# Decoder layer with causal attention, context similarity and ternary feed-forward

A Trainium2 kernel in raw Bass, and a series of changes to it. Each change is traced through the code, then its result is given.

The kernel runs five instruction streams: SP issues DMAs, PE the matmuls and transposes, ACT the activations and copies, DVE the vector work, and Pool the powers and cross-partition steps. Setup and the first turn square and total the attention weights and split them into high and low half-precision parts; setup also computes the first batch's projections from the raw weights. Each `turn` then handles attention and layer norm for one batch while projecting the next one, if there is one, and all but the last two turns work on feed-forward weight chunks, summing magnitudes in "sum" turns and cutting to ternary values in "cut" turns. A second loop of `turn2` bodies runs the feed-forward part. Explicit semaphore counts order the engines, including their reuse of SBUF buffers and PSUM banks.

## The inputs

The reference program's inputs, by name, type and shape:

~~~text
x: float32 [16, 128, 1024]
ctx_4096: float32 [16, 128, 1024]
L0_attn_w_q: float32 [1024, 1024]
L0_attn_w_k: float32 [1024, 1024]
L0_attn_w_v: float32 [1024, 1024]
L0_attn_w_out: float32 [1024, 1024]
L0_xattn_weight: float32 [128, 128, 3]
L0_ffn_w_gate: float32 [2752, 1024]
L0_ffn_w_up: float32 [2752, 1024]
L0_ffn_w_down: float32 [1024, 2752]
~~~

## The kernel

This version passes the check below. Parts that the changes do not touch are left out, as marked.

~~~python
from contextlib import ExitStack
import numpy as np
import concourse.bass as bass
from concourse import mybir
P = 128
B, S, D = 16, 128, 1024
H, HD = 16, 64
KT = D // P
I = 2752
IT = -(-I // P)
HALF = 512
WCH = 16
CW = D * I // WCH // P
SUMS, CUTS = 8, 6
PASS = 3 * WCH // SUMS
PITCH = 1032
MAGIC = 12582912.0
FIT = 2.0 ** 14
FOLD = 2.0 ** -21
GROW = 2.0 ** 10
EPS_LN, EPS_Q, EPS_COS = 1e-5, 1e-5, 1e-8
ALU = mybir.AluOpType
ACT = mybir.ActivationFunctionType
# ... lines 24 to 29 left out
AX_X = mybir.AxisListType.X
RADD = bass.bass_isa.ReduceOp.add
RMAX = bass.bass_isa.ReduceOp.max
CHUNKS = [(c * HALF, min(HALF, I - c * HALF)) for c in range(-(-I // HALF))]
SPLITS_ACT = [n for n in range(4 * KT) if n % 4 and not 2 * KT <= n < 3 * KT]
HT_USES = ((0, 6), (6, 12), (12, 17), (17, 22))
HQ_NEEDS = [-(-min(hi * P, I) * 4 // I) for _, hi in HT_USES]
def apart(eng):
    eng.nop(nofuse=True)
class Steps:
    def __init__(self, eng, sem):
        self.eng, self.sem, self.start, self.turn, self.n = eng, sem, 0, 0, 0
    def done(self, ins):
        ins.then_inc(self.sem, 1)
        self.n += 1
        return self.n
    def wait(self, n):
        self.eng.wait_ge(self.sem, self.start + self.turn + n)
    def loop(self, turn, per):
        self.start, self.turn, self.n, self.per = self.start + self.n, turn * per, 0, per
# ... lines 50 to 53 left out
DVE_TURN = {"sum": 19, "cut": 31}
POOL_TURN = {"sum": 5, "cut": 5}
DVE_TURN2 = 19
def decoder(nc, x, xT_in, ctx, wqT, wkT, wvT, woT, w_ffn, conv_w, cos, sin, causal, ident, out):
    x1_dram = nc.dram_tensor("x1_scratch", (B, S, D), F32, kind="Internal").ap()
    sim_dram = nc.dram_tensor("sim_scratch", (B, 3, PITCH), F32, kind="Internal").ap()
    tern_dram = nc.dram_tensor("ternary_scratch", (3 * WCH, P, CW), U8, kind="Internal").ap()
    with ExitStack() as stack:
        def sb(name, shape, dt):
            return stack.enter_context(nc.sbuf_tensor(name, shape, dt))
        def sem(name):
            return stack.enter_context(nc.semaphore(name))
        ps = stack.enter_context(nc.psum_tensor("ps", [P, 8, HALF], F32))
# ... lines 67 to 104 left out
        sinb = sb("sinb", [P, 2, HD // 2], F32)
        maskb = sb("maskb", [P, P], F32)
        x_in = sb("x_in", [P, D], F32)
        xT = sb("xT", [P, 2, KT, P], F16)
        xfit = sb("xfit", [P, 9], F32)
        scale0 = sb("scale0", [P, 3], F32)
        wo_raw = sb("wo_raw", [P, 2, D], F32)
        undo = sb("undo", [P, 3, 2], F32)
        rope_c = sb("rope_c", [P, HALF], F32)
        rope_s = sb("rope_s", [P, HALF], F32)
        q = sb("q", [P, D], F32)
        k = sb("k", [P, D], F32)
        v = sb("v", [P, D], F32)
# ... lines 118 to 235 left out
        def tr_pair(b, j):
            return b * 4 + j
        def pj_uses(n, j):
            return j // 2 if isinstance(n, int) and n == 0 else n * 4 + (j // 2 - 1)
        def pj_out(b):
            return 4 * B - 1 if isinstance(b, int) and b == B - 1 else b * 4 + 6
        def raw_w(n):
            return weights[:, n + 2] if n < 4 * KT - 2 else wo_raw[:, n - (4 * KT - 2)]
        idle_tern = tern[:].rearrange("p a n -> p (a n)")
        squares = idle_tern.bitcast(BF16)[:, 0:D]
        ones = idle_tern.bitcast(F32)[:, D // 2:D // 2 + P]
        def raw_wait(eng, n):
            m, t = (n - 2) // KT, (n - 2) % KT
            if n >= 2 and m < 3:
                if t == KT - 1:
                    eng.wait_ge(pj_full[1], m + 1)
                else:
                    eng.wait_ge(raw_used, (KT - 1) * m + t + 1)
        PJ, TR, SC, OB = 0, 2, 4, 6
        NORM = 7
        TH, AC = 4, 6
        def turns(eng, body, steps=None, between=None, per=None):
            for mode, lo, hi in (("sum", 0, PASS), ("cut", PASS, B - 2)):
                if between is not None and mode == "cut":
                    between()
                body(lo, mode, True, True)
# ... lines 262 to 271 left out
        def _(sp):
            for dst, src in ((idf[:], ident), (cosb[:], cos), (sinb[:], sin.rearrange("p (e i) -> p e i", e=2)),
                             (maskb[:], causal)):
                sp.dma_start(dst, src).then_inc(const_in, 16)
            sp.dma_start(v[:], xT_in[0]).then_inc(x0_loaded, 16)
            for m, w in enumerate((wqT, wkT, wvT, woT)):
                for h in range(KT // 2):
                    n = KT * m + 2 * h
                    sp.dma_start(weights[:, n + 2:n + 4] if n < 4 * KT - 2 else wo_raw[:], w.rearrange("(k p) n -> p k n", p=P)[:, 2 * h:2 * h + 2]) \
                        .then_inc(w_in[m][h], 16)
                if m == 0:
                    sp.dma_start(x_in[:], xT_in[1]).then_inc(x_loaded, 16)
            sp.wait_ge(set_up, 4)
            sp.dma_start(sim_dram[:, 0, 0:1], zrow[0:B], allow_slow_non_contiguous=True).then_inc(sims_stored, 16)
            def load_sims(n):
                for kk in range(3):
                    for row in range(3):
                        lo, hi = (-(-max(P * r - kk, 0) // 3) for r in (row, row + 1))
                        for at, to in ((lo, lo + 32), (lo + 32, hi)):
                            sp.dma_start(sims[kk][at:to], sim_dram[bass.ds(n, 1), row, 0:D].broadcast_to([to - at, D])) \
                                .then_inc(sims_loaded[kk], 16)
            def load_x1(n):
                sp.dma_start(x1p[:, 1:D + 1], x1_dram[bass.ds(n, 1)].rearrange("o s d -> s (o d)")).then_inc(x1_loaded, 16)
            def turn(b, mode, has_next, has_next2):
# ... lines 296 to 300 left out
                def w_store(c):
                    u = b - PASS
                    sp.wait_ge(wch_free[c % 2], wch_uses(b, mode, c) + 1)
                    apart(sp)
                    sp.dma_start(tern_dram[bass.ds(u * CUTS + c, 1)].rearrange("o p n -> p (o n)"), tern[:, c % 2].bitcast(U8)) \
                        .then_inc(tern_stored[c % 2], 16)
# ... lines 307 to 309 left out
                if has_next2:
                    sp.wait_ge(parts_ready, b + 2)
                    sp.dma_start(x_in[:], xT_in[bass.ds(b + 2, 1)].rearrange("o p n -> p (o n)")).then_inc(x_loaded, 16)
                sp.wait_ge(ctx_squared, b)
                sp.wait_ge(ctx_mult, b)
                row = ctx[bass.ds(b, 1)].rearrange("o (p j) c -> p (o j) c", j=8)
                sp.dma_start(ctx9[:, 0:8], row).then_inc(ctx_loaded, 16)
                sp.dma_start(ctx9[0:P - 1, 8:9], row[1:P, 0:1]).then_inc(ctx_loaded, 16)
                def residual_load():
                    sp.dma_start(xres, x[bass.ds(b, 1)].rearrange("o s d -> s (o d)")).then_inc(xres_loaded, 16)
                if not (isinstance(b, int) and b == 0):
                    sp.wait_ge(x1_stored, b * 16)
                residual_load()
                if not has_next:
                    for m, w8m in enumerate((gate8, up8)):
                        src = tern_dram[m * WCH:(m + 1) * WCH].rearrange("r p n -> (r p n)").rearrange("(k p n) -> p k n", p=P, n=I)
                        for t in (0, 4):
                            sp.dma_start(w8m[:, t:t + 4].bitcast(U8), src[:, t:t + 4]).then_inc(ffn_in, 16)
                    src = tern_dram[2 * WCH:3 * WCH].rearrange("r p n -> (r p n)").rearrange("(i n) -> i n", n=D)
# ... lines 329 to 333 left out
                if has_next and not has_next2:
                    for w in range(2):
                        sp.wait_ge(pj_full[w], pj_uses(B - 1, 5) + 1)
                        sp.wait_ge(tern_stored[w], 16 * 3 * WCH // 2)
                    load_x1(0)
# ... lines 339 to 344 left out
                        if mode == "cut":
                            w_store(c - 2)
                        w_load(c)
                    if mode == "cut":
                        w_store(CUTS - 2)
                        w_store(CUTS - 1)
                if not has_next:
                    sp.wait_ge(weighed, 3)
                    load_sims(1)
                    sp.wait_ge(pair_free[0], 1)
                    load_x1(1)
                sp.wait_ge(sims_ready, b + 1)
                for j, row in ((0, 1), (1, 2), (1, 0)):
                    off = 1 if row == 0 else 0
# ... lines 359 to 380 left out
        def _(pe):
            def transposes(pair, tiles, first_wait=None):
                for w in range(2):
                    pe.wait_ge(tr_free[w], pair)
                    for t in range(4):
                        ins = nc.tensor.transpose(ps[:, TR + w, t * P:(t + 1) * P], tiles[4 * w + t], idf[:])
                    ins.then_inc(tr_full[w], 1)
            def product(bank, partsT, weights, half, split=None):
                for t in range(KT):
                    if split is not None:
                        pe.wait_ge(w_split, split + t + 1)
                    for a, w in ((0, 0), (0, 1), (1, 0)):
                        ins = nc.tensor.matmul(ps[:, bank], partsT[:, a, t], weights[:, t, w, half * HALF:(half + 1) * HALF],
                                               start=(t == 0 and a + w == 0), stop=(t == KT - 1 and a == 1))
                return ins
            def qkv(n, j):
                m, half = ((0, 0), (1, 0), (0, 1), (1, 1), (2, 0), (2, 1))[j]
                if j == 0:
                    pe.wait_ge(parts_ready, n + 1)
                pe.wait_ge(pj_free[j % 2], pj_uses(n, j))
                product(PJ + j % 2, xT, w_parts[:, m], half).then_inc(pj_full[j % 2], 1)
            def conv(n, uses):
                if not (isinstance(uses, int) and uses == 0):
# ... lines 404 to 411 left out
            def xq_T(n, uses):
                pe.wait_ge(xq_ready, n + 1)
                if not (isinstance(uses, int) and uses == 0):
                    pe.wait_ge(pair_free[1], uses)
                bank = ps[:, 2].bitcast(BF16)
                for t in range(KT):
                    ins = nc.tensor.transpose(bank[:, t * P:(t + 1) * P], xq[:, t * P:(t + 1) * P], idb[:])
                ins.then_inc(pair_full[1], 1)
            def w_total(m):
                pe.wait_ge(w_squared, KT * (m + 1))
                nc.tensor.matmul(ps[:, NORM, KT * m:KT * (m + 1)], ones, wsq[:, m], start=True, stop=True) \
                    .then_inc(w_norm, 1)
            def first_qkv(m):
                at = (PJ, TR, PJ)[m]
                if m == 2:
                    for half in range(2):
                        pe.wait_ge(pj_free[half], 1)
                for t in range(KT):
                    if t % 2 == 0:
                        pe.wait_ge(w_in[m][t // 2], 16)
                    for half in range(2):
                        ins = nc.tensor.matmul(ps[:, at + half], v[:, t * P:(t + 1) * P],
                                               weights[:, KT * m + t + 2, half * HALF:(half + 1) * HALF],
                                               start=(t == 0), stop=(t == KT - 1))
                        if t == KT - 1:
                            ins.then_inc(pj_full[half], 1)
                    if t < KT - 1:
                        ins.then_inc(raw_used, 1)
                    if t == (KT - 1, KT - 2, KT - 3)[m]:
                        w_total(m)
            def turn(b, mode, has_next, has_next2):
                def proj(j):
                    if has_next:
                        qkv(b + 1, j)
                def qk_T(u):
                    pe.wait_ge(roped, 4 if isinstance(b, int) and b == 0 else b * 4 + (2 * u + 2))
                    transposes(tr_pair(b, u), [s[:, (4 * u + t) * P:(4 * u + t + 1) * P] for s in (q, k) for t in range(4)])
                def scores(u):
# ... lines 450 to 460 left out
                def pv(u):
                    for w in range(2):
                        pe.wait_ge(tr_free[w], tr_pair(b, 2 + u) + 1)
                    for c in range(2):
                        pe.wait_ge(pj_free[c], pj_uses(b, 4 + c) + 1)
                    pe.wait_ge(oT_ready, b * 2 + u)
                    for t in range(4):
                        for r in range(2):
                            h = 8 * u + 2 * t + r
                            ins = nc.tensor.matmul(ps[64 * r:64 * r + 64, OB + u, t * P:(t + 1) * P], v[:, h * HD:(h + 1) * HD],
                                                   probT[:, r, t], start=True, stop=True)
                    ins.then_inc(pv_full, 1)
# ... lines 473 to 490 left out
                proj(4)
                if isinstance(b, int) and b == 0:
                    pe.wait_ge(w_scale, 4)
                pv(1)
                proj(5)
                pe.wait_ge(oT_ready, b * 2 + 2)
                if not has_next:
                    pe.wait_ge(pair_free[0], 1)
                for c in range(2):
                    pe.wait_ge(pj_free[c], pj_out(b))
                    first = isinstance(b, int) and b == 0 and c == 0
                    product(PJ + c, oT, w_parts[:, 3], c, 3 * KT if first else None).then_inc(pj_full[c], 1)
                    if c == 0 and not has_next:
                        xq_T(0, 0)
            pe.wait_ge(set_up, 1)
            pe.wait_ge(x0_loaded, 16)
            for m in range(3):
                first_qkv(m)
            pe.wait_ge(const_in, 64)
            turns(pe, turn)
            def turn2(i, has_next):
# ... lines 512 to 536 left out
                for t in range(IT):
                    if t in (0, 12):
                        for w in range(2):
                            pe.wait_ge(trh_free[w], i * 2 + (1 if t == 0 else 2))
                        apart(pe)
                    if t == 19 and has_next:
# ... lines 543 to 555 left out
        def _(act):
            def copy_bank(w, pair, dst):
                act.wait_ge(tr_full[w], pair + 1)
                nc.scalar.copy(dst, ps[:, TR + w].rearrange("p (t n) -> p t n", t=4)).then_inc(tr_free[w], 1)
            def high_x(n):
                act.wait_ge(x_scale, n + 1)
                first = isinstance(n, int) and n == 1
                if not first:
                    act.wait_ge(pj_full[1], pj_uses(n - 1, 5) + 1)
                nc.scalar.mul(xT[:, 0].rearrange("p t n -> p (t n)"), x_in[:], xfit[:, 4:5]) \
                    .then_inc(parts_high, 2 if first else 1)
            def v_chunk(n, c):
                act.wait_ge(pj_full[c], pj_uses(n, 4 + c) + 1)
                if isinstance(n, int) and n == 0:
                    act.wait_ge(w_scale, 3)
                    nc.scalar.mul(v[:, c * HALF:(c + 1) * HALF], ps[:, PJ + c], scale0[:, 2:3]).then_inc(pj_free[c], 1)
                else:
                    act.wait_ge(pv_full, n * 2)
                    nc.scalar.mul(v[:, c * HALF:(c + 1) * HALF], ps[:, PJ + c], FOLD).then_inc(pj_free[c], 1)
            def round_x(n):
                act.wait_ge(xs_ready, n + 1)
                nc.scalar.activation(xrnd, x2n, ACT.Identity, scale=xscale[:, 0:1], bias=magic[:, 0:1]) \
                    .then_inc(x_rounded, 1)
            def high_w(n):
                m, t = n // KT, n % KT
                act.wait_ge(w_scale, m + 1)
                raw_wait(act, n)
                if n >= 2:
                    act.wait_ge(w_split, n - 1)
                nc.scalar.mul(w_parts[:, m, t, 0], raw_w(n), wnorm[:, m, 2:3]).then_inc(w_high, 1)
            def conv_high_part(n, kk):
                act.wait_ge(weighed, n * 3 + (kk + 1))
                if not (isinstance(n, int) and n == 0 and kk == 0):
                    act.wait_ge(conv_ready, n * 3 + kk)
                nc.scalar.copy(conv_parts[:, kk, 0], convG[:, kk + 1]).then_inc(conv_high, 1)
            def turn(b, mode, has_next, has_next2):
                first = isinstance(b, int) and b == 0
                def square_wo(lo, hi):
                    if first:
                        for t in range(lo, hi):
                            square(3 * KT + t)
# ... lines 597 to 600 left out
                def abs_chunk(c):
                    if mode == "sum":
                        act.wait_ge(wch_loaded[c % 2], b * (16 * SUMS // 2) + 16 * (c // 2 + 1))
                        nc.scalar.activation(wch[:, c % 2], wch[:, c % 2], ACT.Abs,
                                             accum_out=abs_part[:, bass.ds(b * SUMS + c, 1)]).then_inc(wch_free[c % 2], 1)
                def exps(u):
                    for r in range(2):
                        act.wait_ge(max_ready, b * 4 + (2 * u + r + 1))
                        for t in range(4):
                            h = 8 * u + 2 * t + r
                            ins = nc.scalar.activation(prob[:, r, t], prob[:, r, t], ACT.Exp, scale=undo[:, 0, 0:1],
                                                       bias=negmax[:, r, t:t + 1], accum_out=rowsum[:, h:h + 1])
                        ins.then_inc(exp_ready, 1)
                def oT_high_part(u):
                    if u == 0:
                        act.wait_ge(pj_full[1], b * 4 + 3)
                    act.wait_ge(pv_full, b * 2 + (u + 1))
                    nc.scalar.copy(oT[:, 0, 4 * u:4 * u + 4], ps[:, OB + u].rearrange("p (t n) -> p t n", n=P)) \
                        .then_inc(oT_high, 1)
                last = not has_next
                for w in range(2):
                    copy_bank(w, tr_pair(b, 0), qkT[:, w])
                square_wo(0, 2)
                if last:
                    conv_high_part(0, 0)
                act.wait_ge(scores_full, b * 2 + 1)
                for w in range(2):
                    copy_bank(w, tr_pair(b, 1), qkT[:, w])
                exps(0)
                if last:
                    conv_high_part(0, 1)
                act.wait_ge(ctx_loaded, b * 32 + 32)
                act.wait_ge(dots_ready, b)
                nc.scalar.square(sq[:], ctx9[:]).then_inc(ctx_squared, 1)
                square_wo(2, 5)
                if not first:
                    abs_chunk(0)
                act.wait_ge(pv_full, b * 2)
                for w in range(2):
                    copy_bank(w, tr_pair(b, 2), probT[:, w])
                if last:
                    conv_high_part(0, 2)
                exps(1)
                square_wo(5, KT)
                if first:
                    abs_chunk(0)
                abs_chunk(1)
                oT_high_part(0)
                abs_chunk(2)
                abs_chunk(3)
                act.wait_ge(pv_full, b * 2 + 1)
                for w in range(2):
                    copy_bank(w, tr_pair(b, 3), probT[:, w])
# ... lines 654 to 671 left out
                abs_chunk(7)
            def square(n):
                m, t = n // KT, n % KT
                act.wait_ge(w_in[m][t // 2], 16)
                if n:
                    act.wait_ge(w_squared, n)
                nc.scalar.activation(squares, raw_w(n), ACT.Square,
                                     accum_out=wsq[:, m, t:t + 1]).then_inc(w_squared, 1)
            for n in range(KT):
                square(n)
                if n == 1:
                    high_x(1)
            for n in range(2 * KT):
                square(n + KT)
                if n in SPLITS_ACT:
                    high_w(n)
            v_chunk(0, 0)
            v_chunk(0, 1)
            turns(act, turn)
            def turn2(i, has_next):
                for c, (at, n) in enumerate(CHUNKS):
                    w = c % 2
                    act.wait_ge(pair_full[w], i * 4 + (2 + c // 2))
                    nc.scalar.activation(silu[:, w, 0:n], ps[:, 2 * w, 0:n], ACT.Silu, scale=xscale[:, 1:2]) \
                        .then_inc(silu_ready, 1)
                    if has_next and 1 <= c <= 3:
                        conv_high_part(i + 1, c - 1)
                act.wait_ge(hs_ready, i + 1)
                for a in (0, 2):
                    nc.scalar.activation(hquarter(a), hquarter(a), ACT.Identity,
# ... lines 702 to 709 left out
        def _(dve):
            st = Steps(dve, dve_steps)
            def rope(n, j):
                dve.wait_ge(pj_full[j % 2], pj_uses(n, j) + 1)
                dve.wait_ge(roped, n * 4 + j)
                src = ps[:, PJ + j % 2]
                nc.vector.scalar_tensor_tensor(out=rope_c[:].rearrange("p (h d) -> p h d", d=HD),
                                               in0=src.rearrange("p (h d) -> p h d", d=HD), scalar=FOLD,
                                               in1=cosb[:].unsqueeze(1).broadcast_to([P, 8, HD]), op0=ALU.mult, op1=ALU.mult)
                src = src.rearrange("p (h i e) -> p e h i", i=HD // 2, e=2)
                dst = rope_s[:].rearrange("p (h i e) -> p e h i", i=HD // 2, e=2)
                for e in range(2):
                    ins = nc.vector.scalar_tensor_tensor(out=dst[:, e], in0=src[:, 1 - e], scalar=FOLD,
                                                         in1=sinb[:, e].unsqueeze(1).broadcast_to([P, 8, HD // 2]),
                                                         op0=ALU.mult, op1=ALU.mult)
                ins.then_inc(pj_free[j % 2], 1)
            def power(dst, src):
                return nc.vector.tensor_scalar(dst.bitcast(U32), src.bitcast(U32), 0x7F800000, None, ALU.bitwise_and)
            def x_maximum(n):
# ... lines 729 to 734 left out
                nc.vector.tensor_reduce(xfit[:, 0:1], v[:] if first else x_in[:], AX_X, ALU.max,
                                        apply_absolute_value=True).then_inc(x_max, 1)
            def x_factors(n):
                dve.wait_ge(x_max_all, n + 1)
# ... lines 739 to 747 left out
            def x_undo(slot):
                st.done(nc.vector.scalar_tensor_tensor(out=undo[:, slot, 0:1], in0=xfit[:, 5:6], scalar=xfit[:, 5:6],
                                                       in1=wboth[:, 0:1], op0=ALU.mult, op1=ALU.mult))
                s = st.done(nc.vector.tensor_scalar(undo[:, slot, 1:2], xfit[:, 5:6], wboth[:, 1:2], None, ALU.mult))
                st.wait(s)
            def low_x(n):
                dve.wait_ge(parts_high, n + 1)
                high, low = (xT[:, a].rearrange("p t n -> p (t n)") for a in range(2))
                nc.vector.scalar_tensor_tensor(out=low, in0=x_in[:], scalar=xfit[:, 4:5], in1=high, op0=ALU.mult,
                                               op1=ALU.subtract).then_inc(parts_ready, 2 if isinstance(n, int) and n == 1 else 1)
            def thresholds():
                for w in range(2):
                    dve.wait_ge(wch_free[w], 3 * WCH // 2)
                nc.vector.reduce_sum(abs_sum[:, 0:3], abs_part[:].rearrange("p (m c) -> p m c", m=3), AX_X).then_inc(abs_done, 1)
                dve.wait_ge(abs_summed, 1)
                s = st.done(nc.vector.tensor_scalar(wsc[:], abs_all[:, 0:3], 1.0 / (D * I), EPS_Q, ALU.mult, ALU.max))
# ... lines 764 to 768 left out
            def scale_steps(src, scale):
                st.wait(st.done(nc.vector.tensor_reduce(amax[:, 0:1], src, AX_X, ALU.max, apply_absolute_value=True)))
                st.wait(st.done(nc.vector.tensor_scalar(amax[:, 1:2], amax[:, 0:1], EPS_Q, 1.0 / 127.0, ALU.max, ALU.mult)))
                return nc.vector.reciprocal(scale, amax[:, 1:2])
# ... lines 773 to 783 left out
            def convw_factors():
# ... lines 785 to 790 left out
                high, low = (convw_parts[:, a].rearrange("p k n -> p (k n)") for a in range(2))
                st.wait(st.done(nc.vector.tensor_scalar(high, convw, cfit[:, 3:4], None, ALU.mult)))
                nc.vector.scalar_tensor_tensor(out=low, in0=convw, scalar=cfit[:, 3:4], in1=high, op0=ALU.mult,
                                               op1=ALU.subtract).then_inc(convw_ready, 1)
# ... lines 795 to 802 left out
            def conv_low_part(n, kk):
                dve.wait_ge(conv_high, n * 3 + (kk + 1))
                nc.vector.tensor_tensor(conv_parts[:, kk, 1], convG[:, kk + 1], conv_parts[:, kk, 0], ALU.subtract) \
                    .then_inc(conv_ready, 1)
# ... lines 807 to 825 left out
            def split_w(m, tiles):
                for t in tiles:
                    n = KT * m + t
                    high, low = w_parts[:, m, t, 0], w_parts[:, m, t, 1]
                    if n >= 2:
                        dve.wait_ge(w_split, n - 1)
                    if n in SPLITS_ACT:
                        dve.wait_ge(w_high, SPLITS_ACT.index(n) + 1)
                    else:
                        raw_wait(dve, n)
                        st.wait(st.done(nc.vector.tensor_scalar(high, raw_w(n), wnorm[:, m, 2:3], None, ALU.mult)))
                    nc.vector.scalar_tensor_tensor(out=low, in0=raw_w(n), scalar=wnorm[:, m, 2:3], in1=high,
                                                   op0=ALU.mult, op1=ALU.subtract).then_inc(w_split, 1)
            def turn(b, mode, has_next, has_next2):
                first = isinstance(b, int) and b == 0
                def split_more(m, lo, hi):
                    if first:
                        split_w(m, range(lo, hi))
                def cut_chunk(c):
                    if mode == "cut":
                        u = b - PASS
                        dve.wait_ge(wch_free[(c + 1) % 2], wch_uses(b, mode, c + 1))
                        s = st.done(nc.vector.tensor_copy(thr[:], thr_all[:, bass.ds(u * CUTS + c, 1)].rearrange("p o a -> p (o a)")))
                        st.wait(s)
                        dve.wait_ge(wch_loaded[c % 2], wch_uses(b, mode, c) * 16 + 16)
                        apart(dve)
                        s = st.done(nc.vector.tensor_scalar(below[:], wch[:, c % 2], thr[:, 1:2], None, ALU.is_lt, saturate=False))
                        st.wait(s)
                        dve.wait_ge(tern_stored[c % 2], u * (16 * CUTS // 2) + 16 * (c // 2))
                        apart(dve)
                        nc.vector.scalar_tensor_tensor(out=tern[:, c % 2], in0=wch[:, c % 2], scalar=thr[:, 0:1], in1=below[:],
                                                       op0=ALU.is_gt, op1=ALU.subtract, saturate=False).then_inc(wch_free[c % 2], 1)
                def mask_max(u):
                    dve.wait_ge(scores_full, b * 2 + (u + 1))
                    dve.wait_ge(tr_full[1], b * 4 if u == 0 else tr_pair(b, 2) + 1)
                    for r in range(2):
                        n = b * 4 + (2 * u + r + 1)
                        nc.vector.tensor_tensor(prob[:, r], ps[:, SC + r].rearrange("p (t n) -> p t n", t=4),
                                                maskb[:].unsqueeze(1).broadcast_to([P, 4, P]), ALU.min).then_inc(scores_free, 1)
                        dve.wait_ge(scores_free, n)
                        s = st.done(nc.vector.tensor_reduce(negmax[:, r], prob[:, r], AX_X, ALU.max))
                        st.wait(s)
                        nc.vector.tensor_scalar(negmax[:, r], negmax[:, r], undo[:, 0, 0:1], -1.0, ALU.mult, ALU.mult) \
                            .then_inc(max_ready, 1)
                def normalise(u):
                    for r in range(2):
                        dve.wait_ge(exp_ready, b * 4 + (2 * u + r + 1))
                        sums = slice(8 * u + r, 8 * u + 8, 2)
                        st.wait(st.done(nc.vector.reciprocal(rinv[:, sums], rowsum[:, sums])))
                        nc.vector.tensor_tensor(prob[:, r], prob[:, r], rinv[:, sums].unsqueeze(2).broadcast_to([P, 4, P]),
                                                ALU.mult).then_inc(prob_ready, 1)
                def oT_low_part(u):
                    dve.wait_ge(oT_high, b * 2 + (u + 1))
                    nc.vector.tensor_tensor(oT[:, 1, 4 * u:4 * u + 4], ps[:, OB + u].rearrange("p (t n) -> p t n", n=P),
                                            oT[:, 0, 4 * u:4 * u + 4], ALU.subtract).then_inc(oT_ready, 1)
                last = not has_next
                if has_next:
                    rope(b + 1, 0)
                mask_max(0)
                if last:
                    conv_low_part(0, 0)
                split_more(2, 6, 7)
                normalise(0)
                if has_next:
                    rope(b + 1, 1)
                else:
                    conv_low_part(0, 1)
                    convw_factors()
                split_more(2, 7, 8)
                mask_max(1)
                if last:
                    conv_low_part(0, 2)
                dve.wait_ge(ctx_squared, b + 1)
                dve.wait_ge(sims_ready, b)
                nc.vector.reduce_sum(nsq[:], sq[:], AX_X).then_inc(norms_ready, 1)
                cut_chunk(0)
                normalise(1)
                if has_next:
                    rope(b + 1, 2)
                oT_low_part(0)
                if last:
                    residual(0, 0)
                    norm_sums(x2n)
                cut_chunk(1)
                if has_next:
                    rope(b + 1, 3)
                if first:
                    w_factors(3)
                    st.wait(st.done(nc.vector.tensor_tensor(wboth[:, 1:2], wnorm[:, 2, 3:4], wnorm[:, 3, 3:4], ALU.mult)))
                    x_undo(1)
                    st.wait(st.done(nc.vector.tensor_tensor(undo[:, 0, 1:2], xfit[:, 7:8], wboth[:, 1:2], ALU.mult)))
# ... lines 917 to 923 left out
                dve.wait_ge(ctx_mult, b + 1)
                nc.vector.reduce_sum(dot[:], sq[:, 0:8], AX_X).then_inc(dots_ready, 1)
                if last:
                    integers_x(0)
                else:
                    oT_low_part(1)
                split_more(3, 4, KT)
                if has_next2:
                    x_factors(b + 2)
                cut_chunk(3)
                cut_chunk(4)
                if has_next2:
                    x_undo(2)
                    low_x(b + 2)
                dve.wait_ge(xres_loaded, b * 16 + 16)
                for c in range(2):
                    if c == 1 and not has_next:
                        xqT_out(0)
                    dve.wait_ge(pj_full[c], pj_out(b) + 1)
                    half = xres[:, c * HALF:(c + 1) * HALF]
                    nc.vector.scalar_tensor_tensor(out=half, in0=ps[:, PJ + c], scalar=undo[:, 0, 1:2], in1=half,
                                                   op0=ALU.mult, op1=ALU.add).then_inc(pj_free[c], 1)
                    dve.wait_ge(pj_free[c], pj_out(b) + 1)
                    s = st.done(nc.vector.bn_stats(stats[:, c], half))
                    if c == 0:
                        cut_chunk(5)
                    if c == 0 and has_next and not has_next2:
                        dve.wait_ge(convw_in, 16)
                        nc.vector.tensor_reduce(cfit[:, 0:1], convw, AX_X, ALU.max, apply_absolute_value=True).then_inc(conv_max, 1)
                        dve.wait_ge(set_up2, 2)
                        for kk in range(3):
                            weigh(0, kk)
# ... lines 956 to 961 left out
                s = st.done(nc.vector.bn_aggr(mv[:], stats[:].rearrange("p a b -> p (a b)")))
                st.wait(s)
                nc.vector.tensor_scalar(rstd[:, 0:1], mv[:, 1:2], EPS_LN, None, ALU.add).then_inc(var_ready, 1)
                dve.wait_ge(rstd_ready, b + 1)
                nc.vector.tensor_scalar(xres, xres, mv[:, 0:1], rstd[:, 1:2], ALU.subtract, ALU.mult) \
                    .then_inc(x1_ready, 1)
            def w_factors(m):
                dve.wait_ge(w_norm, m + 1)
                st.wait(st.done(nc.vector.reduce_sum(wnorm[:, m, 0:1], ps[:, NORM, KT * m:KT * (m + 1)], AX_X)))
                nc.vector.tensor_scalar(wnorm[:, m, 0:1], wnorm[:, m, 0:1], 1e-36, None, ALU.max).then_inc(w_norm_sum, 1)
                dve.wait_ge(w_norm_all, m + 1)
                st.wait(st.done(power(wnorm[:, m, 1:2], wnorm[:, m, 1:2])))
                ins = nc.vector.tensor_scalar(wnorm[:, m, 2:3], wnorm[:, m, 1:2], 2.0 * FIT, None, ALU.mult)
                if m < 3:
                    st.wait(st.done(ins))
                    ins = nc.vector.tensor_tensor(scale0[:, m:m + 1], wnorm[:, m, 2:3], xfit[:, 8:9], ALU.mult)
                ins.then_inc(w_scale, 1)
                dve.wait_ge(w_scale, m + 1)
                st.wait(st.done(nc.vector.reciprocal(wnorm[:, m, 3:4], wnorm[:, m, 2:3])))
            def first_rope(j):
                m, half = j // 2, j % 2
                dve.wait_ge(pj_full[half], m + 1)
                dve.wait_ge(roped, j)
                src = ps[:, (PJ, TR)[m] + half]
                nc.vector.scalar_tensor_tensor(out=rope_c[:].rearrange("p (h d) -> p h d", d=HD),
                                               in0=src.rearrange("p (h d) -> p h d", d=HD), scalar=scale0[:, m:m + 1],
                                               in1=cosb[:].unsqueeze(1).broadcast_to([P, 8, HD]), op0=ALU.mult, op1=ALU.mult)
                src = src.rearrange("p (h i e) -> p e h i", i=HD // 2, e=2)
                dst = rope_s[:].rearrange("p (h i e) -> p e h i", i=HD // 2, e=2)
                for e in range(2):
                    ins = nc.vector.scalar_tensor_tensor(out=dst[:, e], in0=src[:, 1 - e], scalar=scale0[:, m:m + 1],
                                                         in1=sinb[:, e].unsqueeze(1).broadcast_to([P, 8, HD // 2]),
                                                         op0=ALU.mult, op1=ALU.mult)
                ins.then_inc(pj_free[half], 1)
            nc.vector.memset(ones, 1.0).then_inc(set_up, 1)
            nc.vector.memset(expo[:], -0.5).then_inc(set_up, 1)
            nc.vector.memset(zrow[:], 0.0).then_inc(set_up, 1)
            nc.vector.memset(magic[:], MAGIC)
            nc.vector.memset(ctx9[96:128, 8:9], 0.0)
            dve.wait_ge(const_in, 64)
            nc.vector.tensor_copy(idb[:], idf[:]).then_inc(set_up, 1)
            x_maximum(0)
            x_factors(0)
            st.done(nc.vector.tensor_copy(xfit[:, 7:8], xfit[:, 5:6]))
            st.wait(st.done(nc.vector.reciprocal(xfit[:, 8:9], xfit[:, 5:6])))
            x_maximum(1)
            x_factors(1)
            low_x(1)
            w_factors(0)
            first_rope(0)
            first_rope(1)
            split_w(0, range(KT))
            w_factors(1)
            first_rope(2)
            split_w(1, range(2))
            first_rope(3)
            split_w(1, range(2, KT))
            st.wait(st.done(nc.vector.scalar_tensor_tensor(out=wboth[:, 0:1], in0=wnorm[:, 0, 3:4], scalar=HD ** -0.5,
                                                           in1=wnorm[:, 1, 3:4], op0=ALU.mult, op1=ALU.mult)))
            st.wait(st.done(nc.vector.scalar_tensor_tensor(out=undo[:, 0, 0:1], in0=xfit[:, 7:8], scalar=xfit[:, 7:8],
# ... lines 1022 to 1025 left out
            def turn2(i, has_next):
# ... lines 1027 to 1073 left out
                norm_sums(y)
                norm_out(y[:], i * 2 + 3 if has_next else 2 * B).then_inc(out_ready, 1)
            turn2(0, True)
            with dve.Fori(1, B - 1) as i:
# ... lines 1078 to 1082 left out
        def _(pool):
# ... lines 1084 to 1098 left out
            def w_root(m):
                pool.wait_ge(w_norm_sum, m + 1)
                nc.gpsimd.tensor_tensor(wnorm[:, m, 1:2], wnorm[:, m, 0:1], expo[:, 0, 0:1], ALU.pow).then_inc(w_norm_all, 1)
            def rstd_out(n):
                pool.wait_ge(var2_ready, n)
# ... lines 1104 to 1108 left out
            def turn(b, mode, has_next, has_next2):
                if has_next:
                    rope_add(b + 1, 0)
                    rope_add(b + 1, 1)
                pool.wait_ge(ctx_loaded, b * 32 + 32)
                pool.wait_ge(norms_ready, b + 1)
                nc.gpsimd.tensor_tensor(sq[:, 0:8], ctx9[:, 0:8], ctx9[:, 1:9], ALU.mult).then_inc(ctx_mult, 1)
                if not has_next:
                    rstd_out(1)
                if has_next:
                    rope_add(b + 1, 2)
                if isinstance(b, int) and b == 0:
                    w_root(3)
                if has_next2:
                    x_all(b + 2)
                if has_next:
                    rope_add(b + 1, 3)
                pool.wait_ge(dots_ready, b + 1)
                floor, inv, part = (simw[:, s] for s in range(3))
                apart(pool)
                s = st.done(nc.gpsimd.tensor_scalar(floor[:, 0:9], nsq[:], EPS_COS ** 2, None, ALU.max))
                st.wait(s)
                s = st.done(nc.gpsimd.tensor_tensor(inv[:, 0:9], floor[:, 0:9], expo[:, 0], ALU.pow))
                st.wait(s)
                s = st.done(nc.gpsimd.tensor_tensor(part[:, 0:8], nsq[:, 0:8], inv[:, 0:8], ALU.mult))
                s = st.done(nc.gpsimd.tensor_tensor(part[:, 8:16], dot[:], inv[:, 0:8], ALU.mult))
                st.wait(s)
                pool.wait_ge(sims_stored, b * 48 + 16)
                apart(pool)
                st.wait(st.done(nc.gpsimd.tensor_tensor(cosines[:, 0], part[:, 0:8], inv[:, 0:8], ALU.mult)))
                nc.gpsimd.tensor_tensor(cosines[:, 1], part[:, 8:16], inv[:, 1:9], ALU.mult).then_inc(sims_ready, 1)
                if has_next and not has_next2:
                    pool.wait_ge(sims_ready, b + 1)
                    for w in range(2):
                        pool.wait_ge(pj_full[w], pj_uses(B - 1, 5) + 1)
                    st.wait(st.done(nc.gpsimd.memset(down8[64:P, IT - 1], 0.0)))
                    nc.gpsimd.memset(x1p[:, 0:1], 0.0).then_inc(set_up2, 1)
                    nc.gpsimd.memset(x1p[:, D + 1:D + 2], 0.0).then_inc(set_up2, 1)
                    pool.wait_ge(set_up2, 2)
                    pool.wait_ge(conv_max, 1)
                    nc.gpsimd.partition_all_reduce(cfit[:, 1:2], cfit[:, 0:1], P, RMAX).then_inc(conv_max_all, 1)
                pool.wait_ge(var_ready, b + 1)
                nc.gpsimd.tensor_tensor(rstd[:, 1:2], rstd[:, 0:1], expo[:, 0, 0:1], ALU.pow).then_inc(rstd_ready, 1)
# ... lines 1152 to 1174 left out
def kernel(x, ctx_4096, L0_attn_w_q, L0_attn_w_k, L0_attn_w_v, L0_attn_w_out, L0_xattn_weight, L0_ffn_w_gate,
# ... lines 1176 to 1199 left out
    given = [nc.dram_tensor(name, a.shape, mybir.dt.from_np(a.dtype), kind="ExternalInput").ap() for name, a in arrays.items()]
    out = nc.dram_tensor("out", (B, S, D), F32, kind="ExternalOutput").ap()
# ... lines 1202 to 1204 left out
~~~

## The check

Each version is built for the chip and then run in the instruction-level simulator with its race detector on. The run must end, and the outputs must be finite and agree with the reference within bounds. A version can fail by a data race (a PSUM bank conflict among them), a semaphore race, a deadlock, NaN or inf, wrong values, a read of memory that it has not written, or a refusal by the build. The simulator fills memory that was never written with NaN and refuses most reads of bytes that still belong to an earlier tile.

## Change 1, to the kernel above

~~~diff
--- before.py
+++ after.py
@@ -437,7 +437,7 @@
                             ins.then_inc(pj_full[half], 1)
                     if t < KT - 1:
                         ins.then_inc(raw_used, 1)
-                    if t == (KT - 1, KT - 2, KT - 3)[m]:
+                    if t == (KT - 1, 4, 5)[m]:
                         w_total(m)
             def turn(b, mode, has_next, has_next2):
                 def proj(j):
@@ -629,9 +629,6 @@
                 exps(0)
                 if last:
                     conv_high_part(0, 1)
-                act.wait_ge(ctx_loaded, b * 32 + 32)
-                act.wait_ge(dots_ready, b)
-                nc.scalar.square(sq[:], ctx9[:]).then_inc(ctx_squared, 1)
                 square_wo(2, 5)
                 if not first:
                     abs_chunk(0)
@@ -642,6 +639,9 @@
                     conv_high_part(0, 2)
                 exps(1)
                 square_wo(5, KT)
+                act.wait_ge(ctx_loaded, b * 32 + 32)
+                act.wait_ge(dots_ready, b)
+                nc.scalar.square(sq[:], ctx9[:]).then_inc(ctx_squared, 1)
                 if first:
                     abs_chunk(0)
                 abs_chunk(1)
@@ -679,12 +679,14 @@
                                      accum_out=wsq[:, m, t:t + 1]).then_inc(w_squared, 1)
             for n in range(KT):
                 square(n)
-                if n == 1:
-                    high_x(1)
+            high_x(1)
+            for n in range(KT, 2 * KT):
+                square(n)
             for n in range(2 * KT):
-                square(n + KT)
                 if n in SPLITS_ACT:
                     high_w(n)
+                if n < KT:
+                    square(n + 2 * KT)
             v_chunk(0, 0)
             v_chunk(0, 1)
             turns(act, turn)
@@ -879,9 +881,9 @@
                     nc.vector.tensor_tensor(oT[:, 1, 4 * u:4 * u + 4], ps[:, OB + u].rearrange("p (t n) -> p t n", n=P),
                                             oT[:, 0, 4 * u:4 * u + 4], ALU.subtract).then_inc(oT_ready, 1)
                 last = not has_next
+                mask_max(0)
                 if has_next:
                     rope(b + 1, 0)
-                mask_max(0)
                 if last:
                     conv_low_part(0, 0)
                 split_more(2, 6, 7)
@@ -895,13 +897,13 @@
                 mask_max(1)
                 if last:
                     conv_low_part(0, 2)
-                dve.wait_ge(ctx_squared, b + 1)
-                dve.wait_ge(sims_ready, b)
-                nc.vector.reduce_sum(nsq[:], sq[:], AX_X).then_inc(norms_ready, 1)
                 cut_chunk(0)
                 normalise(1)
                 if has_next:
                     rope(b + 1, 2)
+                dve.wait_ge(ctx_squared, b + 1)
+                dve.wait_ge(sims_ready, b)
+                nc.vector.reduce_sum(nsq[:], sq[:], AX_X).then_inc(norms_ready, 1)
                 oT_low_part(0)
                 if last:
                     residual(0, 0)
@@ -931,7 +933,6 @@
                 if has_next2:
                     x_factors(b + 2)
                 cut_chunk(3)
-                cut_chunk(4)
                 if has_next2:
                     x_undo(2)
                     low_x(b + 2)
@@ -946,7 +947,7 @@
                     dve.wait_ge(pj_free[c], pj_out(b) + 1)
                     s = st.done(nc.vector.bn_stats(stats[:, c], half))
                     if c == 0:
-                        cut_chunk(5)
+                        cut_chunk(4)
                     if c == 0 and has_next and not has_next2:
                         dve.wait_ge(convw_in, 16)
                         nc.vector.tensor_reduce(cfit[:, 0:1], convw, AX_X, ALU.max, apply_absolute_value=True).then_inc(conv_max, 1)
@@ -965,6 +966,7 @@
                 dve.wait_ge(rstd_ready, b + 1)
                 nc.vector.tensor_scalar(xres, xres, mv[:, 0:1], rstd[:, 1:2], ALU.subtract, ALU.mult) \
                     .then_inc(x1_ready, 1)
+                cut_chunk(5)
             def w_factors(m):
                 dve.wait_ge(w_norm, m + 1)
                 st.wait(st.done(nc.vector.reduce_sum(wnorm[:, m, 0:1], ps[:, NORM, KT * m:KT * (m + 1)], AX_X)))
@@ -1010,8 +1012,9 @@
             w_factors(0)
             first_rope(0)
             first_rope(1)
-            split_w(0, range(KT))
+            split_w(0, range(3))
             w_factors(1)
+            split_w(0, range(3, KT))
             first_rope(2)
             split_w(1, range(2))
             first_rope(3)
~~~

This change reorders work: ACT's weight squares, high_x(1) and ctx square, DVE's mask_max(0), norms reduce, late cut_chunk calls and split_w(0), and PE's w_total(1). Two things are to be checked: whether PE can post scores_full for turn b before rope(b + 1, 0) releases its bank through pj_free, and whether the waits among square, high_w, w_total, w_factors and split_w form no cycle.

`rope(b + 1, 0)` brings `pj_free[0]` to 4b + 4, the count `qkv(b + 1, 2)` awaits. That call and `mask_max(0)` belong to `turn`, which PE enters by `turns(pe, turn)` after three `first_qkv` calls, so this place lies behind the setup.

In the setup, ACT now issues squares 0 to 15 before its first `high_w`. `w_total(1)` needs `w_squared` 16, `w_factors(1)` needs `w_norm` 2, and those squares wait for no `w_scale`. The waits form no cycle.

The same freedom removes an order. `w_factors(0)` reads `ps[:, NORM, 0:8]` in bank 7. Formerly `high_w(1)`, with its wait for `w_scale` 1, stood ahead of `square(10)`, so `w_squared` 16 proved that read finished. Now it does not: the only other work ahead of square 15, `high_x(1)`, is done before DVE's `low_x(1)`, which awaits its `parts_high` and stands ahead of `w_factors(0)`. `first_qkv(1)` otherwise waits for `w_in[1]`; `pj_free` is awaited only for m = 2. PE can write columns 8 to 15 of bank 7 while DVE reads columns 0 to 7. The Trainium skill's PSUM page counts this as a bank collision even at disjoint columns.

Verdict: it fails with a data race.

Result: the version failed with a data race.

~~~text
PsumBankConflict: PSUM bank conflict (core 0): PE WRITE(ps) and the earlier DVE READ(ps) both use PSUM bank 7, partitions 0-31, and nothing orders them: the earlier instruction is DVE instruction #22 and engine PE is only synchronized with DVE instructions through #19. Two engines may not access one 2048-byte PSUM bank within the same 32-partition quadrant at the same time, reads included and whether or not their bytes overlap (here partitions 0-127 on DVE and 0-127 on PE): the bank is one single-ported RAM per partition and the hardware does not arbitrate. On trn2 the NEFF runs to completion and NRT reports TRAINIUM_NC_ERROR_TYPE_PSUM_COLLISION (NRT_EXEC_COMPLETED_WITH_ERR, code 1004), a colliding read can return corrupted data and a colliding Activation or DVE write is mostly dropped; measured for every pairing of a PE write, an Activation read or write and a DVE read or write in one block, clean across quadrants and across banks. Order the two with a semaphore wait, or put them on different banks. (neuron-cc's scheduler fences such pairs, in a pass concourse does not run; Tile serializes the accesses to each PSUM bank.)
[cut]
~~~

## Change 2, to the kernel above

This one passes the check and is taken as given; a later change starts from it.

~~~diff
--- before.py
+++ after.py
@@ -317,9 +317,10 @@
                 sp.dma_start(ctx9[0:P - 1, 8:9], row[1:P, 0:1]).then_inc(ctx_loaded, 16)
                 def residual_load():
                     sp.dma_start(xres, x[bass.ds(b, 1)].rearrange("o s d -> s (o d)")).then_inc(xres_loaded, 16)
-                if not (isinstance(b, int) and b == 0):
+                first = isinstance(b, int) and b == 0
+                if not first:
                     sp.wait_ge(x1_stored, b * 16)
-                residual_load()
+                    residual_load()
                 if not has_next:
                     for m, w8m in enumerate((gate8, up8)):
                         src = tern_dram[m * WCH:(m + 1) * WCH].rearrange("r p n -> (r p n)").rearrange("(k p n) -> p k n", p=P, n=I)
@@ -348,6 +349,9 @@
                     if mode == "cut":
                         w_store(CUTS - 2)
                         w_store(CUTS - 1)
+                if first:
+                    sp.wait_ge(w_split, 4 * KT)
+                    residual_load()
                 if not has_next:
                     sp.wait_ge(weighed, 3)
                     load_sims(1)
@@ -385,10 +389,8 @@
                     for t in range(4):
                         ins = nc.tensor.transpose(ps[:, TR + w, t * P:(t + 1) * P], tiles[4 * w + t], idf[:])
                     ins.then_inc(tr_full[w], 1)
-            def product(bank, partsT, weights, half, split=None):
+            def product(bank, partsT, weights, half):
                 for t in range(KT):
-                    if split is not None:
-                        pe.wait_ge(w_split, split + t + 1)
                     for a, w in ((0, 0), (0, 1), (1, 0)):
                         ins = nc.tensor.matmul(ps[:, bank], partsT[:, a, t], weights[:, t, w, half * HALF:(half + 1) * HALF],
                                                start=(t == 0 and a + w == 0), stop=(t == KT - 1 and a == 1))
@@ -494,12 +496,13 @@
                 pv(1)
                 proj(5)
                 pe.wait_ge(oT_ready, b * 2 + 2)
+                if isinstance(b, int) and b == 0:
+                    pe.wait_ge(w_split, KT * 4)
                 if not has_next:
                     pe.wait_ge(pair_free[0], 1)
                 for c in range(2):
                     pe.wait_ge(pj_free[c], pj_out(b))
-                    first = isinstance(b, int) and b == 0 and c == 0
-                    product(PJ + c, oT, w_parts[:, 3], c, 3 * KT if first else None).then_inc(pj_full[c], 1)
+                    product(PJ + c, oT, w_parts[:, 3], c).then_inc(pj_full[c], 1)
                     if c == 0 and not has_next:
                         xq_T(0, 0)
             pe.wait_ge(set_up, 1)
~~~

## Change 3, on top of change 2

~~~diff
--- before.py
+++ after.py
@@ -108,7 +108,6 @@
         xT = sb("xT", [P, 2, KT, P], F16)
         xfit = sb("xfit", [P, 9], F32)
         scale0 = sb("scale0", [P, 3], F32)
-        wo_raw = sb("wo_raw", [P, 2, D], F32)
         undo = sb("undo", [P, 3, 2], F32)
         rope_c = sb("rope_c", [P, HALF], F32)
         rope_s = sb("rope_s", [P, HALF], F32)
@@ -239,11 +238,6 @@
             return j // 2 if isinstance(n, int) and n == 0 else n * 4 + (j // 2 - 1)
         def pj_out(b):
             return 4 * B - 1 if isinstance(b, int) and b == B - 1 else b * 4 + 6
-        def raw_w(n):
-            return weights[:, n + 2] if n < 4 * KT - 2 else wo_raw[:, n - (4 * KT - 2)]
-        idle_tern = tern[:].rearrange("p a n -> p (a n)")
-        squares = idle_tern.bitcast(BF16)[:, 0:D]
-        ones = idle_tern.bitcast(F32)[:, D // 2:D // 2 + P]
         def raw_wait(eng, n):
             m, t = (n - 2) // KT, (n - 2) % KT
             if n >= 2 and m < 3:
@@ -277,7 +271,7 @@
             for m, w in enumerate((wqT, wkT, wvT, woT)):
                 for h in range(KT // 2):
                     n = KT * m + 2 * h
-                    sp.dma_start(weights[:, n + 2:n + 4] if n < 4 * KT - 2 else wo_raw[:], w.rearrange("(k p) n -> p k n", p=P)[:, 2 * h:2 * h + 2]) \
+                    sp.dma_start(weights[:, n + 2:n + 4], w.rearrange("(k p) n -> p k n", p=P)[:, 2 * h:2 * h + 2]) \
                         .then_inc(w_in[m][h], 16)
                 if m == 0:
                     sp.dma_start(x_in[:], xT_in[1]).then_inc(x_loaded, 16)
@@ -419,6 +413,7 @@
                 for t in range(KT):
                     ins = nc.tensor.transpose(bank[:, t * P:(t + 1) * P], xq[:, t * P:(t + 1) * P], idb[:])
                 ins.then_inc(pair_full[1], 1)
+            ones = prob[:, 0, 0]
             def w_total(m):
                 pe.wait_ge(w_squared, KT * (m + 1))
                 nc.tensor.matmul(ps[:, NORM, KT * m:KT * (m + 1)], ones, wsq[:, m], start=True, stop=True) \
@@ -585,7 +580,7 @@
                 raw_wait(act, n)
                 if n >= 2:
                     act.wait_ge(w_split, n - 1)
-                nc.scalar.mul(w_parts[:, m, t, 0], raw_w(n), wnorm[:, m, 2:3]).then_inc(w_high, 1)
+                nc.scalar.mul(w_parts[:, m, t, 0], weights[:, n + 2], wnorm[:, m, 2:3]).then_inc(w_high, 1)
             def conv_high_part(n, kk):
                 act.wait_ge(weighed, n * 3 + (kk + 1))
                 if not (isinstance(n, int) and n == 0 and kk == 0):
@@ -618,6 +613,8 @@
                     if u == 0:
                         act.wait_ge(pj_full[1], b * 4 + 3)
                     act.wait_ge(pv_full, b * 2 + (u + 1))
+                    if u == 0 and isinstance(b, int) and b == 0:
+                        act.wait_ge(w_split, 4 * KT)
                     nc.scalar.copy(oT[:, 0, 4 * u:4 * u + 4], ps[:, OB + u].rearrange("p (t n) -> p t n", n=P)) \
                         .then_inc(oT_high, 1)
                 last = not has_next
@@ -678,7 +675,7 @@
                 act.wait_ge(w_in[m][t // 2], 16)
                 if n:
                     act.wait_ge(w_squared, n)
-                nc.scalar.activation(squares, raw_w(n), ACT.Square,
+                nc.scalar.activation(tern[:].rearrange("p a n -> p (a n)").bitcast(BF16)[:, 0:D], weights[:, n + 2], ACT.Square,
                                      accum_out=wsq[:, m, t:t + 1]).then_inc(w_squared, 1)
             for n in range(KT):
                 square(n)
@@ -836,8 +833,8 @@
                         dve.wait_ge(w_high, SPLITS_ACT.index(n) + 1)
                     else:
                         raw_wait(dve, n)
-                        st.wait(st.done(nc.vector.tensor_scalar(high, raw_w(n), wnorm[:, m, 2:3], None, ALU.mult)))
-                    nc.vector.scalar_tensor_tensor(out=low, in0=raw_w(n), scalar=wnorm[:, m, 2:3], in1=high,
+                        st.wait(st.done(nc.vector.tensor_scalar(high, weights[:, n + 2], wnorm[:, m, 2:3], None, ALU.mult)))
+                    nc.vector.scalar_tensor_tensor(out=low, in0=weights[:, n + 2], scalar=wnorm[:, m, 2:3], in1=high,
                                                    op0=ALU.mult, op1=ALU.subtract).then_inc(w_split, 1)
             def turn(b, mode, has_next, has_next2):
                 first = isinstance(b, int) and b == 0
@@ -996,7 +993,7 @@
                                                          in1=sinb[:, e].unsqueeze(1).broadcast_to([P, 8, HD // 2]),
                                                          op0=ALU.mult, op1=ALU.mult)
                 ins.then_inc(pj_free[half], 1)
-            nc.vector.memset(ones, 1.0).then_inc(set_up, 1)
+            nc.vector.memset(prob[:, 0, 0], 1.0).then_inc(set_up, 1)
             nc.vector.memset(expo[:], -0.5).then_inc(set_up, 1)
             nc.vector.memset(zrow[:], 0.0).then_inc(set_up, 1)
             nc.vector.memset(magic[:], MAGIC)
~~~

This change drops wo_raw for rows of weights, moves the ones into prob[:, 0, 0], and makes turn 0's first oT_high_part wait for w_split at 4 * KT. Two things are to be checked: whether prob[:, 0, 0] still holds 1.0 at every w_total, m = 3 included, and whether DVE can post all 4 * KT w_split increments before it needs oT_high from that copy.

`first_qkv` totals m = 0 to 2, and turn 0's `w_factors(3)` awaits `w_norm` 4, which `w_total(3)` posts. `w_total(3)` waits for `w_squared` 32, and squares 29 to 31 stand in `square_wo(5, KT)`, after `exps(1)`. By then `mask_max(0)`, `exps(0)`, `normalise(0)`, `mask_max(1)` and `exps(1)` have written `prob[:, 0]`, so the ones are gone. `exps(1)` has also posted `exp_ready` 3, which releases `normalise(1)` to rewrite `prob[:, 0]` on DVE. `w_total` awaits `w_squared`, an ACT count, and not `prob_ready`. PE's read and DVE's write are unordered.

At the second place, DVE waits for `oT_high` 1 in `oT_low_part(0)` ahead of `split_more(3, 4, KT)`, so at most 28 `w_split` counts exist. ACT's copy that posts `oT_high` 1 waits for 32. That circle is a second fault, a deadlock.

The race is met first: `normalise(1)` precedes `oT_low_part(0)` on DVE, the squares precede `oT_high_part(0)` on ACT, and in the printed lines PE first awaits `oT_ready` 1 in `pv(1)`, behind its `w_scale` 4 wait.

Verdict: it fails with a data race.

Result: the version failed with a data race.

~~~text
RaceCondition: Single-core race (core 0)
READ(prob) without proper synchronization with prior op WRITE(prob) which is DVE instruction #114, but this READ is only synchronized with DVE instructions through #111.
Prior Instruction I-4047 : DVE TensorTensor wait:S[dve_steps]>=43 out=[dt.float32@prob_set:[[1024, 128], [1, 512]]] in=[dt.float32@prob_set:[[1024, 128], [1, 512]], dt.float32@rinv_set+8:[[16, 128], [2, 4], [0, 128]]] op=AluOpType.mult  update:S[prob_ready]++1
Current Instruction I-820 :  PE Matmult wait:S[w_squared]>=32 out=[dt.float32@ps_set+3608:[[4096, 128], [1, 8]]] in=[dt.float32@wsq_set+24:[[32, 128], [1, 8]], dt.float32@prob_set:[[1024, 128], [1, 128]]] start_tensor_calc=True stop_tensor_calc=True tile_size=(128, 128) tile_position=(0, 0)  update:S[w_norm]++1
~~~

## Change 4, to the kernel above

~~~diff
--- before.py
+++ after.py
@@ -494,12 +494,13 @@
                 pv(1)
                 proj(5)
                 pe.wait_ge(oT_ready, b * 2 + 2)
+                if isinstance(b, int) and b == 0:
+                    pe.wait_ge(w_split, KT * 4)
                 if not has_next:
                     pe.wait_ge(pair_free[0], 1)
                 for c in range(2):
                     pe.wait_ge(pj_free[c], pj_out(b))
-                    first = isinstance(b, int) and b == 0 and c == 0
-                    product(PJ + c, oT, w_parts[:, 3], c, 3 * KT if first else None).then_inc(pj_full[c], 1)
+                    product(PJ + c, oT, w_parts[:, 3], c).then_inc(pj_full[c], 1)
                     if c == 0 and not has_next:
                         xq_T(0, 0)
             pe.wait_ge(set_up, 1)
~~~

This change makes PE wait in turn 0 for w_split at KT * 4 before the output projection, and stops passing per-tile split counts to product. Two things are to be checked: whether DVE and ACT can finish all KT * 4 splits without anything PE issues after that wait, and whether the single wait orders every write of w_parts[:, 3] before both products read it.

PE's wait just above the new one, `pe.wait_ge(oT_ready, b * 2 + 2)`, is met by `oT_low_part(1)`, and DVE's next call is `split_more(3, 4, KT)`, tiles 28 to 31. DVE makes tile 28's high half itself. Tiles 29 to 31 need ACT's `high_w`, which awaits `w_scale` 4 and `w_split` 28, 29 and 30; `raw_wait` adds nothing there, since (n - 2) // KT is 3. PE itself awaited `w_scale` 4 before `pv(1)`. The former per-tile waits ran from 25 to 32 inside the first product, and PE posts no count between the new line and the eighth of them. Count 32 therefore depends on nothing PE issues later.

`split_w` posts one `w_split` with each tile's low write, and issues that write only after the tile's high half, through `st.wait` or `w_high`. With 4 * 8 = 32 tiles, count 32 means every half is written. The wait precedes `for c in range(2):`, so both products of `w_parts[:, 3]` follow it, and the default `split=None` skips the inner wait.

Verdict: it passes the check.

Result: the version passed the check.
